# A change to a kernel

A Trainium2 kernel in raw Bass. Each change is traced through the code before it is run; then its result is given, and at the end why.

## The inputs

From the reference program:

~~~python
kernel_name = 'mk_gnn_resnorm_d4_gnn_r64_ac9b98'
~~~

The reference program's inputs, by name, type and shape:

~~~text
x: float32 [100000, 128]
src: int32 [25000]
dst: int32 [25000]
edge_type_9: int32 [25000]
L0_gnn_W: float32 [128, 128]
L0_gnn_gamma: float32 [128]
L0_gnn_beta: float32 [128]
L1_gnn_W: float32 [128, 128]
L1_gnn_attn_w: float32 [256]
L2_gnn_gamma: float32 [128]
L2_gnn_beta: float32 [128]
L2_gnn_W_self: float32 [128, 128]
L2_gnn_W_neigh: float32 [128, 128]
L2_gnn_b: float32 [128]
L3_gnn_W_msg: float32 [128, 128]
L3_gnn_b_msg: float32 [128]
L3_gnn_edge_embed: float32 [9, 128]
L3_gnn_W_ih: float32 [384, 128]
L3_gnn_W_hh: float32 [384, 128]
L3_gnn_b_ih: float32 [384]
L3_gnn_b_hh: float32 [384]
~~~

## The kernel

This version passes the check below. Parts that the changes do not touch are left out, as marked.

~~~python
from contextlib import ExitStack
import concourse.bass as bass
from concourse import mybir
F32 = mybir.dt.float32
I32 = mybir.dt.int32
BF16 = mybir.dt.bfloat16
ALU = mybir.AluOpType
ACT = mybir.ActivationFunctionType
AX = mybir.AxisListType.X
DS = bass.ds
P = 128
D = 128
# ... lines 13 to 18 left out
R = 4
class Phase:
    def __init__(self, steps, stages, rings, st, rg, base):
        self.steps, self.st, self.rg = steps, st, rg
        self.mult, self.dmas = dict(stages), dict(rings)
        self.base = {k: base.get(k, 0) for k in list(self.mult) + [(k, r) for k in self.dmas for r in range(R)]}
        for k, m in self.mult.items():
# ... lines 26 to 30 left out
    def done(self, name, g, k=None):
        m = self.mult[name]
        return self.st[name], g * m + (self.base[name] + (m if k is None else k))
# ... lines 34 to 36 left out
    def old(self, g, n=R):
        return not isinstance(g, int) or g >= n
class Steps:
    def __init__(self, sem, names):
        self.sem, self.names, self.k = sem, names.split(), 0
    def did(self, ins, name):
        assert self.names[self.k] == name, (self.names[self.k], name)
        self.k += 1
        ins.then_inc(self.sem, 1)
    def at(self, name):
        return self.sem, self.names.index(name) + 1
def pipeline(eng, steps, stages):
    lag = max(o for o, _ in stages)
    lo, hi = -(-(lag + R) // R) * R, steps // R * R
    for i in range(lo):
        for o, body in stages:
            if 0 <= i - o < steps:
                body(i - o, (i - o) % R)
    if hi > lo:
        with eng.Fori(lo // R, hi // R) as block:
            for k in range(R):
                for o, body in stages:
                    body(block * R + (k - o), (k - o) % R)
    for i in range(max(hi, lo), steps + lag):
        for o, body in stages:
            if 0 <= i - o < steps:
                body(i - o, (i - o) % R)
def gnn_program(nc, x, src, dst, etype, w0, gamma0, beta0, w1, attn, gamma2, beta2, w_self, w_neigh, b2,
                w_msg, b_msg, embed, w_ih, w_hh, b_ih, b_hh, out):
    N, E = x.shape[0], src.shape[0]
    T = -(-E // (8 * P)) * 8
    HT = T // 2
    NS = P * T
    BIG = 1 << 20
    W = 8
# ... lines 72 to 74 left out
    assert TAILP * W == N - (ND - 1) * BLK and T == 200
    C1N = ND // 2
    GS = T // 4
    ctx = ExitStack()
    with ctx:
        def sb(name, shape, dt=F32):
            return ctx.enter_context(nc.sbuf_tensor(name, shape, dt))
        def sem(name):
            return ctx.enter_context(nc.semaphore(name))
# ... lines 84 to 87 left out
        dst_d = nc.dram_tensor("dst_d", [NS], F32)
# ... lines 89 to 94 left out
        def nodes(t, g):
            if isinstance(g, int):
                return t[g * BLK:min(N, (g + 1) * BLK), :].rearrange("(p t) d -> p t d", t=W)
            return t[DS(g * BLK, BLK), :].rearrange("(p t) d -> p t d", t=W)
        def tiles(t, g, n):
            if isinstance(g, int):
                return t[:, g * n:(g + 1) * n]
            return t[:, DS(g * n, n)]
        S = sb("S", [P, T, D])
# ... lines 104 to 107 left out
        srci, dgi, sci = sb("srci", [P, T], I32), sb("dgi", [P, T], I32), sb("sci", [P, T], I32)
        dstc = sb("dstc", [P, T])
        dprev = sb("dprev", [P, T])
        lastc = sb("lastc", [P, T])
        typec = sb("typec", [P, T])
        rdeg, sS, sD, ew, mx = sb("rdeg", [P, T]), sb("sS", [P, T]), sb("sD", [P, T]), sb("ew", [P, T]), sb("mx", [P, T])
# ... lines 114 to 118 left out
        wa_b = sb("wa_b", [P, 2, D])
# ... lines 120 to 129 left out
        nwt, nwi = sb("nwt", [P, 2, W]), sb("nwi", [P, W], I32)
        epsc = sb("epsc", [P, 1])
        PS = ctx.enter_context(nc.psum_tensor("PS", [P, 8, 512], F32))
        def bank(b, n=1):
            return PS[:, b:b + n, :]
        def wide(b):
# ... lines 136 to 141 stand in the diff
            return col[:, k:k + n]
        G2, B2, BM, A1, A2, BIH, BHH, BR, BZ, CC, TM = 0, 1, 2, 3, 4, 5, 8, 11, 12, 13, 14
        st = {k: sem("s_" + k) for k in (
            "bn1 ag1 sq1 rc1 nm1 xn gm y bn2 ag2 sq2 rc2 nm2 ya apa tr ev h mm rel q r3 sq3 u tg eg tc ec "
            "g0 g1 sg0 sg1 th ot tn w nw ix so mk sm cv qq sdp").split()}
        rg = {k: [sem(f"{k}{r}") for r in range(R)] for k in "ldx ldg ldc sto st2 gat plc sct".split()}
        loaded, bounce = sem("loaded"), sem("bounce")
        pool_pass = sem("pool_pass")
        V = Steps(sem("dve_steps"),
                  "idf idx cen embc parts wcx oh sDv seqv e seqe exa rv")
        PEQ = Steps(sem("pe_steps"), "ids emb wcx sdv sdb ev mb")
        ACQ = Steps(sem("act_steps"), "exp rv")
        POOL = Steps(sem("pool_steps"), "consts ident")
        SEQ = Steps(sem("scan_steps"), "a0 a2 a5 b0 b2 c0 c2 c5")
        SPQ = sem("sp_steps")
# ... lines 157 to 160 left out
        GATHER, SUM = "gat:4 plc", "mk sm:4 cv:4"
        LN1, LN2 = "bn1 ag1 sq1 rc1 nm1", "ya bn2 ag2 sq2 rc2 nm2 apa"
        CS = "tr ev g0 g1 sg0 sg1 th ot tn:2 w:3 y bn2 ag2 nw:13 apa"
# ... lines 164 to 168 left out
        ph["L0"] = phase(T // W, LN1 + " xn gm y " + LN2 + " tr ev h rel sdp:2 so", "ldx ldg sto sct:8")
# ... lines 170 to 172 left out
        ph["L1"] = phase(T // W, "tr ev y so " + LN2, "ldx ldg sto sct:8")
# ... lines 174 to 176 left out
        ph["L2"] = phase(T // W, LN1 + " u tr ev tg eg y so " + LN2, "ldx ldg sto sct:8")
# ... lines 178 to 180 left out
        ph["L3"] = phase(GS, "tr tg tc ev eg ec g0 sg0 th ot tn:2 w:3 y bn2 ag2 nw:13 apa so", "ldx ldg ldc sct:4")
        def finish(eng, name, but=()):
            q = ph[name]
            for k, n in q.end.items():
                if k in but or (isinstance(k, tuple) and k[0] in but):
                    continue
                eng.wait_ge(rg[k[0]][k[1]] if isinstance(k, tuple) else st[k], n)
        def begins_after(eng, *names):
            for n in names:
                finish(eng, n)
# ... lines 191 to 197 stand in the diff
        def cring(r):
            return flat(BUF[:, 16:18, :])[:, r * 4 * CNT:(r + 1) * 4 * CNT].rearrange("p (t k) -> p t k", k=CNT)
        oh = flat(BUF[:, 96:112, :])[:, 0:T * CNT].rearrange("p (t k) -> p t k", k=CNT)
        def raw(k, n=1):
            return BUF[:, k:k + n, :]
        RI = flat(BUF[:, 0:8, :]).bitcast(I32).rearrange("p (q h d) -> p q h d", h=2, d=D)
# ... lines 204 to 208 left out
        def scr(k):
            return flat(BUF[:, 112 + 2 * k:114 + 2 * k, :])[:, 0:T]
# ... lines 211 to 218 left out
        def _(sp):
            sp.wait_ge(*POOL.at("consts"))
            def ids(k, v, a0):
# ... lines 222 to 228 left out
            ids(0, dst, 0)
            ids(1, dst, 1)
            ids(2, src, 0)
            ids(3, etype, 0)
# ... lines 233 to 245 left out
            sp.dma_start(gam_b[:, :], gamma0.rearrange("(o f) -> o f", o=1).to_broadcast([P, D])).then_inc(loaded, 16)
# ... lines 247 to 253 left out
            sp_pass = sem("sp_pass")
            def hold():
                sp.sem_inc(sp_pass, 1)
            def dense(name, load, store, lag):
                pipeline(sp, ph[name].steps, [(0, load), (lag, store)])
            def load_x(q, g, r, source, freed, first=X_):
                if q.old(g):
                    for k in freed:
                        sp.wait_ge(*q.done(k, g - R))
                        hold()
                ap = ring(first, r)
                if isinstance(g, int) and source.shape[0] < P:
                    ap = ap[0:source.shape[0]]
                sp.dma_start(ap, source).then_inc(rg["ldx"][r], 16)
            def store_nodes(q, g, r, table, first=O_, key="sto"):
                ap, dest = ring(first, r), table
# ... lines 270 to 276 left out
            def store(g, r):
                sp.wait_ge(*q.done("apa", g))
                hold()
                store_nodes(q, g, r, nodes(tab[1], g))
            dense("A", load, store, 6)
            def sums(name):
                q = ph[name]
                def load(g, r):
                    if q.old(g):
                        sp.wait_ge(*q.done("mk", g - R))
                        hold()
                    ids = dst_d[DS(g * 4 * D, 4 * D)] if not isinstance(g, int) else dst_d[g * 4 * D:(g + 1) * 4 * D]
                    sp.dma_start(flat(ring(DB_, r, 4)), ids.rearrange("(o f) -> o f", o=1).to_broadcast([P, 4 * D]))\
                        .then_inc(rg["ldg"][r], 16)
                def store(g, r):
                    if name in ("S1", "S2"):
                        sp.wait_ge(*q.done("qq", g))
                        hold()
                        sp.dma_start(tiles(slots(agg_d), g, 4), ring(QB_, r, 4)).then_inc(rg["sto"][r], 16)
                    else:
                        sp.wait_ge(*q.done("cv", g))
                        hold()
                        sp.dma_start(tiles(slots(agg_d), g, 4), osum(r)[:, :, 0:D]).then_inc(rg["sto"][r], 16)
                        if name == "S0":
                            sp.dma_start(tiles(slots(cnt_d), g, 4), osum(r)[:, :, D:]).then_inc(rg["sto"][r], 16)
                pipeline(sp, q.steps, [(0, load), (2, store)])
                finish(sp, name)
            def slot_phase(name, k, freed_x, freed_g, done, lag, w=W):
                q = ph[name]
                def load(g, r):
                    load_x(q, g, r, tiles(slots(xs[k]), g, W), freed_x)
                    if q.old(g):
                        for n in freed_g:
                            sp.wait_ge(*q.done(n, g - R))
                            hold()
                    sp.dma_start(ring(G_, r, W) if k else ring(G_, r, W), tiles(slots(agg_d), g, W))\
                        .then_inc(rg["ldg"][r], 16)
                def store(g, r):
                    for n in done:
                        sp.wait_ge(*q.done(n, g))
                        hold()
                    sp.dma_start(tiles(slots(xs[k + 1]), g, W), ring(O_, r)).then_inc(rg["sto"][r], 16)
                pipeline(sp, q.steps, [(0, load), (lag, store)])
# ... lines 320 to 327 left out
            def store2(g, r):
                sp.wait_ge(*q.done("xn", g))
                hold()
                store_nodes(q, g, r, nodes(tab[2], g), A_, "st2")
            def store3(g, r):
                sp.wait_ge(*q.done("apa", g))
                hold()
                store_nodes(q, g, r, nodes(tab[3], g))
            pipeline(sp, q.steps, [(0, load), (3, store2), (7, store3)])
# ... lines 337 to 346 left out
            with nc.allow_non_contiguous_dma(reason="a column of 128 values"):
                def across(tag):
                    bring(row_d[:], vb[:, T - 1:T] if tag == "b" else vb[:, 0:1], SEQ.at(f"{tag}0"))
# ... lines 350 to 355 left out
                bring(row2_d[:], dP[:, T - 1:T])
# ... lines 357 to 370 left out
            def last_layer(name, g0):
# ... lines 372 to 374 left out
                def store(g, r):
                    sp.wait_ge(*q.done("apa", g))
                    hold()
# ... lines 378 to 386 left out
            def load(g, r):
                if q.old(g):
                    sp.wait_ge(*q.done("y", g - R))
                    hold()
                sp.dma_start(ring(X_, r, 4), tiles(slots(xs[3]), g, 4)).then_inc(rg["ldx"][r], 16)
                if q.old(g):
                    sp.wait_ge(*q.done("tg", g - R))
                    hold()
                sp.dma_start(ring(G_, r, 4), tiles(slots(agg_d), g, 4)).then_inc(rg["ldg"][r], 16)
                if q.old(g):
                    sp.wait_ge(*q.done("tc", g - R))
                    hold()
                sp.dma_start(cring(r), tiles(slots(cnt_d), g, 4)).then_inc(rg["ldc"][r], 16)
            pipeline(sp, q.steps, [(0, load)])
            finish(sp, "L3")
        @block.gpsimd
        def _(pool):
            g_ = nc.gpsimd
            def hold():
                pool.sem_inc(pool_pass, 1)
# ... lines 407 to 418 left out
            def gather(name, index, table, dest):
                q = ph[name]
                def fetch(g, r):
                    if q.old(g):
                        pool.wait_ge(*q.moved("plc", g - R, r))
                        hold()
                    g_.tensor_copy(iring[:, r, :], tiles(index, g, 4)).then_inc(st["ix"], 1)
                    pool.wait_ge(*q.done("ix", g))
                    hold()
# ... lines 428 to 431 left out
                def place(g, r):
                    pool.wait_ge(*q.moved("gat", g, r))
                    hold()
                    g_.dma_start(tiles(dest, g, 4), gring[:, r, :, :]).then_inc(rg["plc"][r], 16)
                pipeline(pool, q.steps, [(0, fetch), (2, place)])
                finish(pool, name, ("ix",))
                hold()
            def scatter(name, table, n, done, lag):
                q = ph[name]
                def put(g, r):
                    if q.old(g):
                        pool.wait_ge(*q.moved("sct", g - R, r))
                        hold()
                    g_.tensor_copy(oring[:, r, 0:n], tiles(sci, g, n)).then_inc(st["so"], 1)
                    pool.wait_ge(*q.done("so", g))
                    hold()
                    for k in done:
                        pool.wait_ge(*q.done(k, g))
                        hold()
# ... lines 451 to 455 left out
                pipeline(pool, q.steps, [(0, put)])
                finish(pool, name)
                hold()
            pool.wait_ge(*V.at("idx"))
            gather("G0", srci, x, S)
# ... lines 461 to 463 left out
            gather("G1", srci, tab[1], S)
            finish(pool, "B")
            scatter("L1", tab[2], 8, ("apa",), 3)
            gather("G2", srci, tab[2], S)
            finish(pool, "C1")
            scatter("L2", tab[3], 8, ("apa",), 4)
            gather("G3", srci, tab[3], S)
# ... lines 471 to 479 left out
        def _(dve):
            v = nc.vector
            own = sem("dve_own")
            dpass = sem("dve_pass")
            cnt = 0
            def hold():
                dve.sem_inc(dpass, 1)
# ... lines 487 to 497 left out
            do(v.scalar_tensor_tensor(RF[0:HT, 5], RF[0:HT, 0], float(-BIG), RF[0:HT, 4], ALU.add, ALU.mult))
            step(v.tensor_scalar(RF[0:HT, 5], RF[0:HT, 5], float(BIG), None, ALU.add), "idf")
            dve.wait_ge(*PEQ.at("ids"))
            do(v.tensor_copy(dstc[:, :], PS[:, 0, 0:T]))
            do(v.tensor_copy(srci[:, :], PS[:, 2, 0:T]))
            do(v.tensor_scalar(typec[:, :], PS[:, 3, 0:T], 0.0, float(TYPES - 1), ALU.max, ALU.min))
            do(v.tensor_copy(lastc[:, :], PS[:, 4, 0:T]))
            do(v.tensor_copy(sci[:, :], PS[:, 5, 0:T]))
            step(v.tensor_scalar(dgi[:, :], dstc[:, :], 0.0, None, ALU.max), "idx")
            dve.wait_ge(*POOL.at("ident"))
            do(v.memset(dprev[:, :], -1.0))
            do(v.tensor_scalar(dprev[:, 1:T], dstc[:, 0:T - 1], 1.0, e127[:, 0:1], ALU.add, ALU.mult))
            do(v.tensor_scalar(dprev[:, 1:T], dprev[:, 1:T], -1.0, None, ALU.add))
            do(v.tensor_scalar(cen[:, :], ident[:, :], -1.0 / D, None, ALU.add))
            do(v.tensor_scalar(raw(R_AA)[:, 0, :], onesf[:, :], c(A1), None, ALU.mult))
            do(v.tensor_scalar(raw(R_AA + 1)[:, 0, :], onesf[:, :], c(A2), None, ALU.mult))
            do(v.tensor_scalar(raw(R_GWS)[:, 0, :], raw(R_WS)[:, 0, :], c(G2), None, ALU.mult))
            do(v.tensor_scalar(raw(R_GWN)[:, 0, :], raw(R_WN)[:, 0, :], c(G2), None, ALU.mult))
            do(v.tensor_tensor(c(BR), c(BIH), c(BHH), ALU.add))
            step(v.tensor_tensor(c(BZ), c(BIH + 1), c(BHH + 1), ALU.add), "cen")
# ... lines 518 to 522 left out
            step(v.tensor_scalar(raw(R_EMBT)[:, 0, 0:TYPES], PS[:, 4, 0:TYPES], c(BM), None, ALU.add), "embc")
# ... lines 524 to 526 left out
            do(v.tensor_copy(flat(wa_b), PS[:, 6, 0:2 * D]))
            do(v.tensor_tensor(bias_r[:, 1, :], PS[0:1, 7, 0:D], row[:, 0, :], ALU.add))
            do(v.tensor_tensor(bias_r[:, 2, :], PS[0:1, 7, D:2 * D], bias_r[:, 1, :], ALU.add))
# ... lines 530 to 539 left out
                def f(g, r):
                    if q.old(g, 1):
                        dve.wait_ge(*q.done(name.replace("bn", "ag"), g - 1))
                    for n in needs:
                        dve.wait_ge(*n(g, r))
                    src_ = source(r)
                    n_ = src_.shape[1]
                    for j in range(n_):
                        ins = v.bn_stats(stats[:, j, :], src_[:, j, :])
                    ins.then_inc(st[name], 1)
                return f
            def ag_stage(q, name, after, stats, mv, n=W):
                def f(g, r):
                    dve.wait_ge(*q.done(after, g))
                    hold()
                    for j in range(n):
                        ins = v.bn_aggr(mv[:, r, j, :], stats[:, j, :])
                    ins.then_inc(st[name], 1)
                return f
            def rc_stage(q, name, after, root, inv):
                def f(g, r):
                    dve.wait_ge(*q.done(after, g))
                    v.reciprocal(inv[:, r, :], root[:, r, :]).then_inc(st[name], 1)
                return f
            def nm_stage(q, name, after, mv, inv, nm):
                def f(g, r):
                    dve.wait_ge(*q.done(after, g))
                    v.scalar_tensor_tensor(nm[:, r, :], mv[:, r, :, 0], -1.0, inv[:, r, :], ALU.mult, ALU.mult)\
                        .then_inc(st[name], 1)
                return f
            def ya_stage(q, source, terms, *needs):
                def f(g, r):
                    for n in needs:
                        dve.wait_ge(*n(g, r))
                    dve.wait_ge(*q.done("y", g))
                    v.tensor_tensor(source(r), source(r), terms(r), ALU.add).then_inc(st["ya"], 1)
# ... lines 576 to 578 left out
            def bc(t, r, n=W):
                return t[:, r, 0:n].unsqueeze(2).to_broadcast([P, n, D])
            def first_layer(name):
# ... lines 582 to 586 left out
                def relu(g, r):
# ... lines 588 to 591 left out
                    v.scalar_tensor_tensor(H(r), wide(6), 0.0, ring(X_, r), ALU.max, ALU.add).then_inc(st["rel"], 1)
                def gamma(g, r):
                    dve.wait_ge(*q.done("xn", g))
                    v.tensor_tensor(XN(r), XN(r), gam_b[:, :].unsqueeze(1).to_broadcast([P, W, D]), ALU.mult)\
                        .then_inc(st["gm"], 1)
                prod = gring[:, 0:2, :, :].rearrange("p a b d -> p (a b) d")
                def sdots(g, r):
# ... lines 599 to 601 left out
                    v.tensor_tensor(prod, ring(O_, r), wa_b[:, 1, :].unsqueeze(1).to_broadcast([P, W, D]),
                                    ALU.mult).then_inc(st["sdp"], 1)
                    dve.wait_ge(*q.done("sdp", g, 1))
                    hold()
                    v.tensor_reduce(tiles(sD, g, W), prod, AX, ALU.add).then_inc(st["sdp"], 1)
                bn1 = bn_stage(q, "bn1", st1, H if slot else (lambda r: ring(X_, r)),
                               (lambda g, r: q.done("rel", g)) if slot else (lambda g, r: q.moved("ldx", g, r)))
                bn2 = bn_stage(q, "bn2", st2, ybank(0), lambda g, r: q.done("ya", g))
                stages = ([(1, relu)] if slot else []) + [
# ... lines 611 to 613 left out
                    (2 + o, gamma),
                    (1 + o, nm_stage(q, "nm1", "rc1", mv1, rs1, nm1)),
                    (3 + o, nm_stage(q, "nm2", "rc2", mv2, rs2, nm2)),
                    (o, ag_stage(q, "ag1", "bn1", st1, mv1)),
                    (2 + o, ya_stage(q, ybank(0), XN, lambda g, r: q.done("gm", g))),
                    (2 + o, bn2),
# ... lines 620 to 625 stand in the diff
                    dve.wait_ge(*q.moved("ldg", g, r))
# ... lines 627 to 639 stand in the diff
                    if name == "S0":
                        hold()
                        v.reciprocal(tiles(rdeg, g, 4), osum(r)[:, :, D + TYPES]).then_inc(st["qq"], 1)
                        return
                    if name == "S1":
                        v.tensor_scalar(nm1[:, r, 0:4], osum(r)[:, :, D], 1e-6, None, ALU.max).then_inc(st["qq"], 1)
# ... lines 646 to 649 left out
                    else:
                        by = tiles(rdeg, g, 4).unsqueeze(2).to_broadcast([P, 4, D])
                    if q.old(g):
                        dve.wait_ge(*q.moved("sto", g - R, r))
                    v.tensor_tensor(ring(QB_, r, 4), osum(r)[:, :, 0:D], by, ALU.mult).then_inc(st["qq"], 1)
                pipeline(dve, q.steps, [(0, match)] + ([(1, scale)] if name != "S3" else []))
# ... lines 656 to 658 left out
            for k in range(TYPES):
                do(v.tensor_scalar(oh[:, :, k], typec[:, :], float(k), None, ALU.is_equal))
# ... lines 661 to 665 left out
            def q0(g, r):
                dve.wait_ge(*q.done("rc1", g))
                v.tensor_tensor(rs3[:, r, :], rs1[:, r, :], rs1[:, r, :], ALU.mult).then_inc(st["q"], 1)
            def q1(g, r):
                dve.wait_ge(*q.done("q", g, 1))
                v.tensor_tensor(rs3[:, r, :], rs3[:, r, :], mv1[:, r, :, 1], ALU.mult).then_inc(st["q"], 1)
            def u(g, r):
# ... lines 673 to 676 left out
                v.tensor_tensor(ring(A3_, r % 2), ring(A_, r), bc(rs3, r), ALU.mult).then_inc(st["u"], 1)
            pipeline(dve, q.steps, [
                (0, bn_stage(q, "bn1", st1, lambda r: ring(X_, r), lambda g, r: q.moved("ldx", g, r))),
# ... lines 680 to 685 left out
                (2, u),
                (1, q1),
                (4, ya_stage(q, ybank(2), lambda r: ring(A_, r))),
                (0, ag_stage(q, "ag1", "bn1", st1, mv1)),
                (4, bn_stage(q, "bn2", st2, ybank(2), lambda g, r: q.done("ya", g))),
                (4, ag_stage(q, "ag2", "bn2", st2, mv2))])
# ... lines 692 to 706 stand in the diff
            dve.wait_ge(SPQ, 5)
            do(v.tensor_tensor(penF[:, 1:T], dP[:, 1:T], dP[:, 0:T - 1], ALU.is_equal))
            do(v.tensor_scalar(penF[:, 1:T], penF[:, 1:T], -1.0, NEG, ALU.add, ALU.mult))
            do(v.memset(penF[:, 0:1], -NEG))
            do(v.tensor_copy(penB[:, 0:T - 1], penF[:, 1:T]))
            do(v.memset(penB[:, T - 1:T], -NEG))
            rw = lambda k: row[:, k, :]
            do(v.memset(rw(6), -NEG))
            do(v.tensor_tensor(row[:, 6, 1:P], row[:, 4, 1:P], row[:, 5, 0:P - 1], ALU.is_equal))
            do(v.tensor_scalar(row[:, 6, 1:P], row[:, 6, 1:P], -1.0, NEG, ALU.add, ALU.mult))
            do(v.tensor_tensor(rw(7), rw(4), rw(5), ALU.is_equal))
            do(v.tensor_scalar(rw(7), rw(7), -1.0, NEG, ALU.add, ALU.mult))
            do(v.tensor_tensor(rw(4), rw(7), rw(6), ALU.add))
            do(v.memset(rw(5), -NEG))
            do(v.tensor_tensor(row[:, 5, 0:P - 1], row[:, 7, 0:P - 1], row[:, 6, 1:P], ALU.add))
            do(v.memset(rw(3), -NEG))
            def scan(dst_, pen, val, back):
                if back:
                    return v.tensor_tensor_scan(dst_[:, ::-1], pen[:, ::-1], val[:, ::-1], -NEG, ALU.add, ALU.max)
                return v.tensor_tensor_scan(dst_, pen, val, -NEG, ALU.add, ALU.max)
            def spread(tag, back, first):
                pen = penB if back else penF
                step(scan(vb, pen, va, back), tag + "0", SEQ)
                dve.wait_ge(SPQ, first + 2)
                do(scan(rw(2), rw(5) if back else rw(4), rw(1), back))
                if back:
                    do(v.memset(row[:, 3, P - 1:P], -NEG))
                    step(v.tensor_tensor(row[:, 3, 0:P - 1], row[:, 2, 1:P], row[:, 6, 1:P], ALU.add), tag + "2", SEQ)
                else:
                    do(v.memset(row[:, 3, 0:1], -NEG))
                    step(v.tensor_tensor(row[:, 3, 1:P], row[:, 2, 0:P - 1], row[:, 6, 1:P], ALU.add), tag + "2", SEQ)
                dve.wait_ge(SPQ, first + 4)
                at = slice(T - 1, T) if back else slice(0, 1)
# ... lines 740 to 746 left out
            do(v.tensor_tensor(sS[:, :], sS[:, :], PS[:, 1, 0:T], ALU.add))
            step(v.scalar_tensor_tensor(sS[:, :], sS[:, :], SLOPE, sS[:, :], ALU.mult, ALU.max), "e")
# ... lines 749 to 755 left out
            step(v.tensor_tensor(ew[:, :], sS[:, :], PS[:, 3, 0:T], ALU.subtract), "exa")
# ... lines 757 to 759 left out
            pipeline(dve, q.steps, [
                (2, rc_stage(q, "rc2", "sq2", sd2, rs2)),
                (2, nm_stage(q, "nm2", "rc2", mv2, rs2, nm2)),
                (1, ya_stage(q, ybank(2), lambda r: ring(X_, r), lambda g, r: q.moved("ldx", g, r))),
# ... lines 764 to 766 left out
            def newton(q, k, g, r, n):
                if k:
                    dve.wait_ge(*q.done("nw", g, k))
# ... lines 770 to 772 left out
                if k == 0:
                    ins = v.tensor_scalar(vv, mv2[:, r, 0:n, 1], EPS, None, ALU.add)
                elif k == 1:
                    ins = v.tensor_scalar(nwi[:, 0:n], vv.bitcast(I32), 1, None, ALU.logical_shift_right)
                elif k == 2:
                    ins = v.tensor_scalar(yy.bitcast(I32), nwi[:, 0:n], -1.0, MAGIC, ALU.mult, ALU.add)
                elif k == 12:
                    ins = v.scalar_tensor_tensor(nm2[:, r, 0:n], mv2[:, r, 0:n, 0], -1.0, yy, ALU.mult, ALU.mult)
                elif k % 3 == 0:
                    ins = v.tensor_tensor(tt, yy, yy, ALU.mult)
                elif k % 3 == 1:
                    ins = v.scalar_tensor_tensor(tt, tt, -0.5, vv, ALU.mult, ALU.mult)
                else:
                    ins = v.scalar_tensor_tensor(yy, tt, 1.5, yy, ALU.add, ALU.mult)
                ins.then_inc(st["nw"], 1)
            def gated(name):
# ... lines 789 to 793 left out
                def y(g, r):
# ... lines 795 to 798 left out
                    v.tensor_tensor(Y(r), source, ring(X_, r, n), ALU.add).then_inc(st["y"], 1)
                def w(k):
                    def f(g, r):
                        dve.wait_ge(*(q.done("w", g, k) if k else q.done("th", g)))
                        if k == 0:
                            ins = v.tensor_tensor(XT(r), XT(r), RN(r), ALU.subtract)
                        elif k == 1:
                            ins = v.tensor_tensor(XT(r), XT(r), Z(r), ALU.mult)
                        else:
                            ins = v.tensor_tensor(XT(r), XT(r), RN(r), ALU.add)
                        ins.then_inc(st["w"], 1)
                    return f
                def tn(h):
                    def f(g, r):
                        dve.wait_ge(*q.done(f"sg{h}", g))
                        a = flat(RN(r))[:, 512 * h:512 * (h + 1)]
                        v.scalar_tensor_tensor(a, PS[:, 6 if slot else 4 + 3 * h, :], c(BHH + 2), a, ALU.add, ALU.mult)\
                            .then_inc(st["tn"], 1)
                    return f
                def tn_in(g, r):
                    dve.wait_ge(*q.done("tn", g, 1))
                    v.tensor_tensor(flat(RN(r)), flat(RN(r)), PS[:, 7, :], ALU.add).then_inc(st["tn"], 1)
                def nw(*ks):
                    def f(g, r):
                        for k in ks:
                            if q.old(g) and k == 2:
                                dve.wait_ge(*q.done("apa", g - R))
                            newton(q, k, g, r, n)
# ... lines 827 to 833 stand in the diff
            gated("C1")
            finish(dve, "G2")
            vsq = sem("vsq")
            def row_var(g, r):
                if q.old(g, 1):
                    dve.wait_ge(vsq, g * 3)
                    hold()
                for j in range(W):
                    one = S[:, DS(g * W + j, 1), :] if not isinstance(g, int) else S[:, g * W + j:g * W + j + 1, :]
                    ins = v.bn_stats(st1[:, j, :], one.rearrange("p o d -> p (o d)"))
                ins.then_inc(vsq, 1)
                dve.wait_ge(vsq, g * 3 + 1)
                hold()
# ... lines 847 to 850 left out
                hold()
                v.tensor_scalar(tiles(mx, g, W), mv1[:, 0, :, 1], EPS, None, ALU.add).then_inc(vsq, 1)
            pipeline(dve, T // W, [(0, row_var)])
            dve.wait_ge(vsq, 3 * (T // W))
            hold()
# ... lines 856 to 860 left out
            pipeline(dve, q.steps, [
                (0, bn_stage(q, "bn1", st1, lambda r: ring(X_, r), lambda g, r: q.moved("ldx", g, r))),
# ... lines 863 to 866 left out
                (3, ya_stage(q, ybank(2), lambda r: ring(X_, r))),
# ... lines 868 to 876 left out
        def _(pe):
# ... lines 878 to 883 left out
            PEQ.did(ins, "ids")
# ... lines 885 to 892 left out
            def mm(o, a, b, start=True, stop=True):
                return te.matmul(o, a, b, start=start, stop=stop)
            mm(PS[:, 5, 0:D], cen[:, :], raw(R_GWS)[:, 0, :])
            mm(PS[:, 5, D:2 * D], cen[:, :], raw(R_GWN)[:, 0, :])
            pe.wait_ge(*V.at("embc"))
            for k in range(2):
                mm(PS[:, 6, k * D:(k + 1) * D], raw(R_AA + k)[:, 0, :], raw(R_W1T)[:, 0, :])
            mm(PS[0:1, 7, 0:D], c(B2), raw(R_WS)[:, 0, :])
            mm(PS[0:1, 7, D:2 * D], c(B2), raw(R_WN)[:, 0, :])
            mm(PS[:, 0, 0:3 * D], raw(R_WM)[:, 0, :], flat(raw(R_WIHT, 3)))
            PEQ.did(mm(PS[0:TYPES, 1, 0:3 * D], raw(R_EMBT)[:, 0, 0:TYPES], flat(raw(R_WIHT, 3))), "wcx")
# ... lines 904 to 909 left out
            def total(b, terms, bias):
                for h in range(2):
                    if bias is not None:
                        mm(wide(b)[:, 4 * h:4 * h + 4, :], ones3[:, :], bias3[:, bias:bias + 1, :].to_broadcast([3, 4, D]),
                           True, False)
                    for j in range(4 * h, 4 * h + 4):
                        for k, (left, right) in enumerate(terms):
                            ins = mm(wide(b)[:, j, :], left[:, j, :], right[:, :], bias is None and k == 0,
                                     k == len(terms) - 1 and (bias is None or j == 4 * h + 3))
                return ins
            def first_layer(name):
# ... lines 921 to 923 left out
                base_rows = lambda r: ring(X_, r)
# ... lines 925 to 929 left out
                def h(g, r):
# ... lines 931 to 933 left out
                    for j in range(W):
                        ins = mm(wide(6)[:, j, :], ring(A2_, r % 2)[:, j, :], w0T[:, :])
                    ins.then_inc(st["h"], 1)
                def y(g, r):
# ... lines 938 to 941 left out
                    for hh in range(2):
                        yo = wide(b)[:, 4 * hh:4 * hh + 4, :]
                        mm(yo, ident[:, :], base_rows(r)[:, 4 * hh:4 * hh + 4, :], True, False)
                        ins = mm(yo, ones3[:, :], bias3[:, 0:1, :].to_broadcast([3, 4, D]), False, True)
                    ins.then_inc(st["y"], 1)
                pipeline(pe, q.steps, ([(0, tr), (1, h)] if slot else []) + [(1 + o, y)])
# ... lines 948 to 976 stand in the diff
            pe.wait_ge(*V.at("oh"))
            sums("S0", lambda t_: t_(oh).rearrange("p o d -> p (o d)"), D + CNT)
            first_layer("L0")
            q = ph["B"]
            def trB(g, r):
                pe.wait_ge(*q.done("u", g))
# ... lines 983 to 990 left out
            pipeline(pe, q.steps, [(3, yB), (2, trB)])
# ... lines 992 to 1005 left out
            to_rows(PS[0:HT, 2, :], sS, "ev")
# ... lines 1007 to 1010 left out
            sums("S1", lambda t_: onesf[:, 0:1], D + 1)
# ... lines 1012 to 1021 left out
                total(2 + 2 * (r % 2), [(ring(A2_, r % 2), w1s)], None).then_inc(st["y"], 1)
            pipeline(pe, q.steps, [(0, trG), (0, y1)])
            finish(pe, "L1")
            def gated(name):
                q = ph[name]
                slot = name == "L3"
                n = 4 if slot else W
                XT, RN, Z, Y = gated_rings(slot)
                def ot(g, r):
                    pe.wait_ge(*q.done("w", g))
                    if slot:
                        if q.old(g, 1):
                            pe.wait_ge(*q.done("y", g - 1))
                        turn(PS[:, 3, :].rearrange("p (t d) -> p t d", d=D), XT(r), n).then_inc(st["ot"], 1)
                        return
                    if isinstance(g, int):
                        pe.wait_ge(*q.done("ev", min(g + 2, q.steps - 1)))
                    else:
                        pe.wait_ge(*q.done("ev", g + 2))
                    turn(wide(0), XT(r), n).then_inc(st["ot"], 1)
                def tr(g, r):
                    pe.wait_ge(*q.moved("ldx", g, r))
                    if q.old(g, 3):
# ... lines 1045 to 1047 left out
                    turn(wide(0), ring(X_, r), n).then_inc(st["tr"], 1)
                def gates(h):
                    def f(g, r):
                        pe.wait_ge(*q.done("ev", g))
                        if q.old(g, 1):
                            pe.wait_ge(*q.done(f"sg{h}", g - 1))
                            pe.wait_ge(*q.done("tn", g - 1, h + 1))
                        for k in range(3):
                            ins = mm(PS[:, 2 + 3 * h + k, :], whT[:, k * D:(k + 1) * D],
                                     flat(XT(r))[:, 512 * h:512 * (h + 1)])
                        ins.then_inc(st[f"g{h}"], 1)
                    return f
                def slot_turns(g, r):
# ... lines 1061 to 1065 left out
                    turn(PS[:, 0, :].rearrange("p (t d) -> p t d", d=D), ring(X_, r, 4), 4).then_inc(st["tr"], 1)
# ... lines 1067 to 1072 left out
                def slot_gates(g, r):
# ... lines 1074 to 1079 left out
                    for k in range(3):
                        a = slice(k * D, (k + 1) * D)
                        mm(PS[:, 4 + k, :], whT[:, a], flat(XT(r)), True, k == 2)
                        b = 4 + k if k < 2 else 7
                        mm(PS[:, b, :], wcT[:, a], gt, k == 2, False)
                        ins = mm(PS[:, b, :], wcE[:, a], ct, False, True)
                    ins.then_inc(st["g0"], 1)
                if slot:
                    pipeline(pe, q.steps, [(3, ot), (1, slot_gates), (0, slot_turns)])
                else:
                    pipeline(pe, q.steps, [(3, ot), (1, gates(0)), (0, tr), (1, gates(1))])
# ... lines 1091 to 1111 left out
            pipeline(pe, q.steps, [(1, turns), (2, y2)])
# ... lines 1113 to 1118 left out
        def _(act):
# ... lines 1120 to 1122 left out
                def f(g, r):
                    act.wait_ge(*q.done(after, g))
                    s.activation(out_[:, r, :], source(r), ACT.Sqrt, bias=epsc[:, :]).then_inc(st[name], 1)
                return f
            def apply_stage(q, source, first=0, n=W, stored=True, scatters=False, extra=(), after="nm2"):
                def f(g, r):
                    act.wait_ge(*q.done(after, g))
                    if q.old(g):
                        if stored:
                            act.wait_ge(*q.moved("sto", g - R, r))
                        if scatters:
                            act.wait_ge(*q.moved("sct", g - R, r))
                        for k in extra:
                            act.wait_ge(*q.done(k, g - R))
                    for j in range(first, n):
                        ins = s.activation(ring(O_, r, n)[:, j, :], source(r)[:, j, :], ACT.Identity,
                                           bias=nm2[:, r, j:j + 1], scale=rs2[:, r, j:j + 1])
                    ins.then_inc(st["apa"], 1)
# ... lines 1141 to 1143 left out
            def copy(q, name, after, dest, source, reuse, n):
                def f(g, r):
                    act.wait_ge(*q.done(after, g))
                    if q.old(g, n):
                        act.wait_ge(*q.done(reuse, g - n))
                    s.activation(dest(r), source, ACT.Copy).then_inc(st[name], 1)
# ... lines 1150 to 1157 left out
            def first_layer(name):
# ... lines 1159 to 1161 left out
                rows_ = (lambda r: ring(A3_, r % 2)) if slot else (lambda r: ring(X_, r))
# ... lines 1163 to 1171 left out
                pipeline(act, q.steps, stages)
                finish(act, name)
            def sums(name, width=D):
                q = ph[name]
                def one(g, r):
                    if q.old(g):
                        if "sto" in q.dmas:
# ... lines 1179 to 1187 stand in the diff
            sums("S0", D + CNT)
            first_layer("L0")
            q = ph["B"]
            def x2(g, r):
                act.wait_ge(*q.done("nm1", g))
                if q.old(g):
                    act.wait_ge(*q.moved("st2", g - R, r))
                    act.wait_ge(*q.done("ya", g - R))
                rows_by(ring(A_, r), ring(X_, r), g, r, "xn")
            pipeline(act, q.steps, [
# ... lines 1198 to 1209 left out
            pipeline(act, q.steps, [
# ... lines 1211 to 1214 left out
            def gated(name):
# ... lines 1216 to 1219 left out
                def th(g, r):
                    act.wait_ge(*q.done("tn", g))
                    s.activation(flat(RN(r)), flat(RN(r)), ACT.Tanh, bias=c(BIH + 2)).then_inc(st["th"], 1)
                def sg(h):
                    def f(g, r):
                        act.wait_ge(*q.done(f"g{h}", g))
                        if q.old(g, 2):
                            act.wait_ge(*q.done("w", g - 2))
                        b = 4 if slot else 2 + 3 * h
                        a = slice(512 * h, 512 * (h + 1))
                        s.activation(flat(RN(r))[:, a], PS[:, b, :], ACT.Sigmoid, bias=c(BR))
                        s.activation(flat(Z(r))[:, a], PS[:, b + 1, :], ACT.Sigmoid, bias=c(BZ)).then_inc(st[f"sg{h}"], 1)
                    return f
# ... lines 1233 to 1245 stand in the diff
            gated("C1")
            act.wait_ge(*V.at("rv"))
            ACQ.did(s.activation(ew[:, :], sD[:, :], ACT.Sqrt), "rv")
            sums("S2")
            q = ph["L2"]
            def u2(g, r):
# ... lines 1252 to 1254 left out
                rows_by(ring(A_, r % 2), ring(X_, r), g, r, "u")
            pipeline(act, q.steps, [
# ... lines 1257 to 1285 left out
~~~

## The check

Each version is built for the chip and then run in the instruction-level simulator with its race detector on. The run must end, and the outputs must be finite and agree with the reference within bounds. A version can fail by a data race, a semaphore race, a deadlock, NaN or inf, wrong values, a read of memory that it has not written, or a refusal by the build. The simulator fills memory that was never written with NaN and refuses most reads of bytes that still belong to an earlier tile.

## Change 1, to the kernel above

~~~diff
--- before.py
+++ after.py
@@ -136,6 +136,8 @@
             return PS[:, b:b + 2, :].rearrange("p b (t d) -> p (b t) d", d=D)
         def ring(first, r, w=W):
             return BUF[:, first + r * w:first + (r + 1) * w, :]
+        def bank_of(r, j):
+            return 4 * (r % 2) + j
         def flat(t):
             return t.rearrange("p a b -> p (a b)")
         def c(k, n=1):
@@ -191,7 +193,7 @@
         X_, O_, A_ = 0, 32, 64
         A2_, A3_, A4_, A5_ = 80, 96, 112, 128
         G_ = 112
-        MM_, MC_, DB_, OB_, QB_ = 0, 16, 32, 48, 72
+        MM_, MC_, DB_, OB_, QB_, MX_ = 0, 16, 32, 48, 72, 88
         def osum(r):
             return flat(BUF[:, OB_:OB_ + 24, :])[:, r * 4 * (D + CNT):(r + 1) * 4 * (D + CNT)].rearrange(
                 "p (t d) -> p t d", d=D + CNT)
@@ -620,6 +622,8 @@
                     (2 + o, ag_stage(q, "ag2", "bn2", st2, mv2))] + ([(4 + o, sdots)] if slot else [])
                 pipeline(dve, q.steps, stages)
                 finish(dve, name)
+            def column(t, g, j):
+                return t[:, DS(g * 4 + j, 1)] if not isinstance(g, int) else t[:, g * 4 + j:g * 4 + j + 1]
             def sums(name, weight=None):
                 q = ph[name]
                 def match(g, r):
@@ -627,13 +631,16 @@
                     if q.old(g):
                         dve.wait_ge(*q.done("sm", g - R))
                     for j in range(4):
-                        one = lambda t: t[:, DS(g * 4 + j, 1)] if not isinstance(g, int) else t[:, g * 4 + j:g * 4 + j + 1]
+                        first = j - j % 2
                         ids = ring(DB_, r, 4)[:, j, :]
-                        if weight is None:
-                            v.tensor_scalar(ring(MM_, r, 4)[:, j, :], ids, one(dstc), None, ALU.is_equal)
-                        else:
-                            v.tensor_scalar(ring(MM_, r, 4)[:, j, :], ids, one(dstc), one(weight), ALU.is_equal, ALU.mult)
-                        ins = v.tensor_scalar(ring(MC_, r, 4)[:, j, :], ids, one(dprev), None, ALU.is_equal)
+                        for o, of in [(ring(MM_, r, 4)[:, j, :], j)] + ([(ring(MX_, r, 2)[:, j // 2, :], first)]
+                                                                        if j % 2 else []):
+                            if weight is None:
+                                v.tensor_scalar(o, ids, column(dstc, g, of), None, ALU.is_equal)
+                            else:
+                                v.tensor_scalar(o, ids, column(dstc, g, of), column(weight, g, of),
+                                                ALU.is_equal, ALU.mult)
+                        ins = v.tensor_scalar(ring(MC_, r, 4)[:, j, :], ids, column(dprev, g, first), None, ALU.is_equal)
                     ins.then_inc(st["mk"], 1)
                 def scale(g, r):
                     dve.wait_ge(*q.done("cv", g))
@@ -692,15 +699,19 @@
             finish(dve, "B")
             finish(dve, "G1")
             ssq = sem("ssq")
+            dsum = sem("dsum")
+            def prods(g, r):
+                if q.old(g, 2):
+                    dve.wait_ge(dsum, g - 1)
+                v.tensor_tensor(ring(X_, r % 2), tiles(S, g, W), wa_b[:, 0, :].unsqueeze(1).to_broadcast([P, W, D]),
+                                ALU.mult).then_inc(ssq, 1)
             def dots(g, r):
-                v.tensor_tensor(ring(X_, 0), tiles(S, g, W), wa_b[:, 0, :].unsqueeze(1).to_broadcast([P, W, D]),
-                                ALU.mult).then_inc(ssq, 1)
-                dve.wait_ge(ssq, g * 2 + 1)
+                dve.wait_ge(ssq, g + 1)
                 hold()
-                v.tensor_reduce(tiles(sS, g, W), ring(X_, 0), AX, ALU.add).then_inc(ssq, 1)
-                dve.wait_ge(ssq, g * 2 + 2)
-                hold()
-            pipeline(dve, T // W, [(0, dots)])
+                v.tensor_reduce(tiles(sS, g, W), ring(X_, r % 2), AX, ALU.add).then_inc(dsum, 1)
+            pipeline(dve, T // W, [(0, prods), (1, dots)])
+            dve.wait_ge(dsum, T // W)
+            hold()
             do(v.tensor_tensor(sD[:, :], sD[:, :], lastc[:, :], ALU.mult))
             do(v.tensor_scalar(mx[:, :], lastc[:, :], -1.0, NEG, ALU.add, ALU.mult))
             step(v.tensor_tensor(sD[:, :], sD[:, :], mx[:, :], ALU.add), "sDv")
@@ -827,7 +838,7 @@
                     return f
                 bn = bn_stage(q, "bn2", st2, Y, lambda g, r: q.done("y", g))
                 pipeline(dve, q.steps, [
-                    (3, y), (4, nw(0)), (2, w(0)), (4, nw(1)), (2, w(1)), (4, nw(2)), (2, w(2)), (4, nw(3)),
+                    (4, nw(0)), (2, w(0)), (4, nw(1)), (2, w(1)), (4, nw(2)), (2, w(2)), (4, nw(3)), (3, y),
                     (1, tn(0)), (4, nw(4)), (1, tn_in if slot else tn(1)), (4, nw(5)),
                     (3, bn), (4, nw(6, 7, 8, 9, 10, 11, 12)), (3, ag_stage(q, "ag2", "bn2", st2, mv2, n))])
                 finish(dve, name)
@@ -948,29 +959,35 @@
                 finish(pe, name)
             def sums(name, more=None, width=D):
                 q = ph[name]
-                def product(g, r, j):
-                    k = g * 4 + j
-                    t_ = (lambda a: a[:, DS(k, 1)]) if not isinstance(g, int) else (lambda a: a[:, k:k + 1])
-                    m = ring(MM_, r, 4)[:, j, :]
-                    mm(PS[:, j, 0:D], m, t_(S).rearrange("p o d -> p (o d)"), True, False)
-                    if more is not None:
-                        mm(PS[:, j, D:width], m, more(t_), False, False)
-                def carry(g, r, j):
-                    if j or not isinstance(g, int) or g:
-                        pe.wait_ge(*q.done("cv", g, j))
-                    last_ = osum(r)[:, j - 1, 0:width] if j else osum((r - 1) % R)[:, 3, 0:width]
-                    mm(PS[:, j, 0:width], ring(MC_, r, 4)[:, j, :], last_, False, True).then_inc(st["sm"], 1)
-                def one(g, r):
-                    pe.wait_ge(*q.done("mk", g))
-                    if q.old(g, 1):
-                        pe.wait_ge(*q.done("cv", g - 1, 3))
-                    product(g, r, 0)
-                    product(g, r, 1)
-                    for j in range(4):
-                        carry(g, r, j)
-                        if j < 2:
-                            product(g, r, j + 2)
-                pipeline(pe, q.steps, [(0, one)])
+                def products(k):
+                    def f(g, r):
+                        if k == 0:
+                            pe.wait_ge(*q.done("mk", g))
+                        if q.old(g, 2):
+                            pe.wait_ge(*q.done("cv", g - 2))
+                        for j in (2 * k, 2 * k + 1):
+                            for m, of in [(ring(MM_, r, 4)[:, j, :], j)] + ([(ring(MX_, r, 2)[:, k, :], j - 1)]
+                                                                            if j % 2 else []):
+                                n = g * 4 + of
+                                t_ = (lambda a: a[:, DS(n, 1)]) if not isinstance(g, int) else (lambda a: a[:, n:n + 1])
+                                mm(PS[:, bank_of(r, j), 0:D], m, t_(S).rearrange("p o d -> p (o d)"), of == j, False)
+                                if more is not None:
+                                    mm(PS[:, bank_of(r, j), D:width], m, more(t_), False, False)
+                    return f
+                def carries(k):
+                    def f(g, r):
+                        if k:
+                            pe.wait_ge(*q.done("cv", g, 1))
+                            last_ = osum(r)[:, 1, 0:width]
+                        else:
+                            if q.old(g, 1):
+                                pe.wait_ge(*q.done("cv", g - 1, 3))
+                            last_ = osum((r - 1) % R)[:, 3, 0:width]
+                        for j in (2 * k + 1, 2 * k):
+                            mm(PS[:, bank_of(r, j), 0:width], ring(MC_, r, 4)[:, j, :], last_, False, True)\
+                                .then_inc(st["sm"], 1)
+                    return f
+                pipeline(pe, q.steps, [(0, products(0)), (1, carries(1)), (0, products(1)), (0, carries(0))])
                 finish(pe, name)
             first_layer("A")
             finish(pe, "G0")
@@ -1179,9 +1196,10 @@
                             act.wait_ge(*q.moved("sto", g - R, r))
                         if "qq" in q.mult:
                             act.wait_ge(*q.done("qq", g - R))
-                    for j in range(4):
-                        act.wait_ge(*q.done("sm", g, j + 1))
-                        s.activation(osum(r)[:, j, 0:width], PS[:, j, 0:width], ACT.Copy).then_inc(st["cv"], 1)
+                    for k, j in enumerate((1, 0, 3, 2)):
+                        act.wait_ge(*q.done("sm", g, k + 1))
+                        s.activation(osum(r)[:, j, 0:width], PS[:, bank_of(r, j), 0:width], ACT.Copy)\
+                            .then_inc(st["cv"], 1)
                 pipeline(act, q.steps, [(0, one)])
                 finish(act, name)
             first_layer("A")
@@ -1233,13 +1251,13 @@
                 last_ = apply_stage(q, Y, 0, n, stored=not slot, scatters=slot, after="nw")
                 if slot:
                     pipeline(act, q.steps, [
-                        (5, last_), (2, th), (1, sg(0)),
+                        (2, th), (5, last_), (1, sg(0)),
                         (0, copy(q, "ev", "tr", lambda r: flat(XT(r)), PS[:, 0, :], "ot", R)),
                         (0, copy(q, "eg", "tg", lambda r: flat(ring(64, r % 2, 4)), PS[:, 1, :], "g0", 2)),
                         (0, copy(q, "ec", "tc", lambda r: flat(ring(20, r % 2, 4))[0:CNT], PS[0:CNT, 2, :], "g0", 2))])
                 else:
                     pipeline(act, q.steps, [
-                        (5, last_), (2, th), (1, sg(0)),
+                        (2, th), (5, last_), (1, sg(0)),
                         (0, copy(q, "ev", "tr", lambda r: XT(r), wide(0), "ot", R)),
                         (1, sg(1))])
                 finish(act, name)
~~~

### Trace

**Step 1. Hunks.**
- H1 adds `bank_of(r, j) = 4*(r%2)+j`, so PSUM banks 0 to 7.
- H2 adds `MX_ = 88`, a BUF region.
- H3 adds `column(t, g, j)`. `match` now writes MM, a new MX for odd j, and MC with `dprev` of the pair's first tile.
- H4 splits `dots` into `prods` and `dots`, over ssq, the new dsum, and X_ slots 0 and 1.
- H5 moves DVE `y` behind `nw(3)` in `gated`.
- H6 rewrites PE `sums` as products(0), carries(1) at lag 1, products(1), carries(0). It touches sm, cv and the banks.
- H7 makes the ACT copies run in order 1, 0, 3, 2 from `bank_of`.
- H8 puts ACT `th` before `last_`, twice.

**Step 2. MX space.** `ring(MX_, r, 2)` covers 88+2r to 90+2r, so r=3 ends at 96. QB_ is 72 + 16 = 88 and `oh` starts at 96. OB_ is 48 to 72. There is no overlap. Rows 88 to 96 belonged to A_ and A2_ in the neighbouring phases. The starting waits of `match` are partly left out, but the same function already writes rows 0 to 32, and `finish(dve, "B")` and `finish(dve, name)` wait for whole earlier phases.

**Step 3. Is the pair algebra right?** `dprev` is nonzero-coded only on partition 127: `(dst+1)*e127-1`, which is -1 elsewhere. Tile j=1 of a group gets MM_1·S_1, MX·S_0 with `ids_1 == dstc[:, 0]`, and MC with `dprev[:, 0]`, applied to row 127 of the tile before the pair. A segment reaching back past tile 0 has its running total in that row, so nothing is lost. A segment starting in tile 0 is covered by MX and does not match `dprev[:, 0]`, so nothing is counted twice. Sorted ids are what the old carry also needs. The weight column uses `first` for MX, which belongs to S_{j-1}. For pair 1, tile 3 uses `dprev` of tile 2 and `osum(r)[:, 1]`. That is consistent.

**Step 4. Padding and the first trip.** At g=0, `last_` is osum(3)[:, 3], the same bytes the old j=0 carry read; j=1 now reads them too. Their initial fill is not printed, but an unwritten or NaN value there would already have reached tile 0. The coefficients are zero for ids of 0 or more, since `dprev[:, 0]` is -1. If pad ids are -1 they match many partitions, as before, and the chain is now half as long, so growth is smaller.

**Step 5. Accumulation flags.** For odd j the order is own product with `of == j` True, `more` with False, MX with start False, `more` again, and carry False with stop True. The Trainium skill's PSUM page says the first flag clears the written bits of the whole bank over the quadrants, so columns D:width are overwritten first and added to afterwards. The largest width is D+CNT, well under 512. Each j has its own bank, so no start clears another open group.

**Step 6. sm and cv by number.** PE step 0: products(0)(0), products(1)(0), carries(0)(0), which increments sm for j=1 then j=0. Step 1: products(0)(1), carries(1)(0) for j=3 then j=2, products(1)(1), carries(0)(1). The sm order for each g is 1, 0, 3, 2, equal to ACT's `enumerate((1, 0, 3, 2))`. `done("cv", g, 1)` therefore means tile 1 is copied, and `done("cv", g-1, 3)` means tile 3 is copied. Both match the `last_` they guard.

**Step 7. Bank reuse.** Could products(0)(g) write a bank ACT still reads? Group g uses the set of g-2, and `pe.wait_ge(*q.done("cv", g - 2))` needs all four copies. The other set is the one ACT reads for g-1. Within a group a bank's last matmul carries the increment ACT waits on, so no same-bank pair overlaps. Banks 4 to 7 in earlier phases are closed by `finish(pe, name)`. Between B and S1 the visible readers of PSUM are DVE reads before "exa", behind which mk comes. Some PE lines there are left out.

**Step 8. SBUF reuse.** `match(g)` waits for all four sm of g-4, the last being carries(1)(g-4), issued after every product of that group. The TensorE page says matmuls complete in program order, so MM, MX and MC are free. mk rides on the last MC write, behind the MX write on a FIFO engine. ACT overwrites osum(r)[3] only after an sm of g+4, behind carries(0)(g+1).

**Step 9. Deadlock in sums.** PE step i needs mk(i), then carries(1)(i-1) supplies the copies that `scale(i-1)` awaits. DVE runs `match(i)` before `scale(i-1)`, so mk(i) does not depend on it. SP step i issues load(i) before store(i-2), and the store needs PE step i-1 only. At i=50 PE runs only carries(1)(49), releasing cv(49). Loop bounds: lag 1 gives lo=8, hi=48, and the tail is 48 to 50. The negative offset at k=0 gives r=3 and block*4-1, which is right.

**Step 10. prods and dots.** There are 25 trips. `prods(2)` waits dsum ≥ 1, which is reduce(0), the last reader of slot 0. `dots(g)` waits ssq ≥ g+1, and `prods(g)` was issued a step earlier. One engine makes all increments. The parity of r equals that of g as R=4. The end waits dsum ≥ 25. Rows 8 to 16 of BUF are new here, and B is finished; SP's loads for S1 go to DB_ at 32. The removed second wait is replaced by the dsum waits. Does `prods` need a `hold()`? `ya_stage` waits and then computes without one, so a bare wait is an accepted form.

**Step 11. Moved y and th.** PE tr(i) presumably waits y(i-3); lines 1045-1047 are left out. DVE step i now runs w(i-2) first, which needs th(i-2). ACT issues that first in step i, and it needs tn(i-2) from DVE step i-1. That rests on sg1(i-2) in ACT step i-1, fed by PE step i-1. Nothing that DVE step i runs up to `y(i-3)` needs PE's tr(i), so there is no cycle. nw(2)(i-4) waits apa(i-8), long issued. `last_(i-5)` needs nw(i-5), finished in DVE step i-1. In L3 ot(i-3) waits w(i-3) and y(i-4), both from DVE step i-1. `bn` still follows y and waits on it.

**Step 12. Aliasing after the move.** Could th(i-2), now ahead of `last_(i-5)`, damage what that reads? th works in place on RN(i-2), which sg had already written a step earlier, before `last_(i-5)` in both orders. No new exposure appears. The rings of `gated_rings` are left out.

**Step 13. Operand rules.** `column` gives [P, 1] fp32 scalars as before, and MX has the form of MM as a stationary operand. The new indices stay inside T, since `first` never exceeds j.

**Step 14. Weighing.** No fault was followed to an end. The riskiest new access is the write to the alternating banks, closed by the wait on `done("cv", g - 2)`; next is the permuted sm order, which ACT's tuple matches. The remaining risk is in unseen lines that may use banks 4 to 7 or BUF rows 88 to 96. The forecast is a pass.

Verdict before the run: it passes the check (chance of passing: 88 in 100).

### Result

The version failed with a data race.

~~~text
PsumBankConflict: PSUM bank conflict (core 0): PE WRITE(PS) and the earlier DVE READ(PS) both use PSUM bank 0, partitions 0-31, and nothing orders them: the earlier instruction is DVE instruction #12198 and engine PE is only synchronized with DVE instructions through #12196.
Prior Instruction I-11747 : DVE TensorTensor wait:S[s_apa]>=291 out=[dt.float32@BUF_set+12288:[[18432, 128], [1, 1024]]] in=[dt.float32@PS_set:[[4096, 128], [1, 1024]], dt.float32@BUF_set+2048:[[18432, 128], [1, 1024]]] op=AluOpType.add  update:S[s_y]++1
Current Instruction I-18626 :  PE Matmult wait:S[s_ev]>=197 out=[dt.float32@PS_set:[[4096, 128], [1, 128]]] in=[dt.float32@ident_set:[[128, 128], [1, 128]], dt.float32@BUF_set+11264:[[18432, 128], [1, 128]]] start_tensor_calc=True stop_tensor_calc=True is_transpose=True tile_size=(128, 128) tile_position=(0, 0) 
~~~

## Trying a fix

PE's transpose reads BUF row 88 (11264/128) and writes bank 0. That fits `ot` in gated C1 with r=3. DVE #12198 is `y` with r=2: it reads `wide(0)` and X row 16. Moving `y` behind `w(2)` and `nw(3)` set the fault off. Before, `w(g)` also proved `y(g-1)`; now it stops at #12196, likely `w(2)`. In earlier trips `tr(g+2)`, which likely waits for `y(g-1)`, covers it. In the tail `min(g + 2, q.steps - 1)` repeats the last `ev`, likely the 197, and no new `tr` runs, so `ot` of the last two groups lacks that cover. A repair must order `ot(g)` after `y(g-1)`. The slot branch has this wait; sharing it keeps the new DVE order. No other printed place shows the slip.

~~~diff
--- before.py
+++ after.py
@@ -1047,7 +1047,7 @@
                 def ot(g, r):
                     pe.wait_ge(*q.done("w", g))
+                    if q.old(g, 1):
+                        pe.wait_ge(*q.done("y", g - 1))
                     if slot:
-                        if q.old(g, 1):
-                            pe.wait_ge(*q.done("y", g - 1))
                         turn(PS[:, 3, :].rearrange("p (t d) -> p t d", d=D), XT(r), n).then_inc(st["ot"], 1)
                         return
~~~

Every `ot(g)` now follows the last DVE read of `wide(0)`, tail included. No cycle appears: in PE step i the wait asks for `y(i-4)`, from DVE step i-1, which needs `ot(i-4)` and likely `apa(i-6)`, both from the step before. All `y` increments come from DVE in order, so the count is sound. L3 keeps the same waits. The remaining risk is a second fault in S2, L2, S3 or L3, which this one may have hidden; a pass is the likelier end. Chance of passing: 86 in 100.

The patched version passed the check.

The run confirms that the shared `y(g - 1)` wait orders `ot(g)` behind the read; it was not run on a chip. That the tail alone was exposed rests on the left-out lines of `tr`, so the run does not show it. The patch is a real ordering and a cure. The overlap of `ot(g)` with `y(g-1)` that it forbids in C1 is the conflict itself. The try says that all `y` increments come from DVE; that holds in C1 and L3, while in other phases, such as L1, PE makes them, and the base count takes those in. Putting `(3, y)` back first would also mend it, but would undo that hunk.

## Why change 1 failed

A wait on one DVE stage also covers the DVE stages issued before it. With `(3, y)` first in the list, `y(g-1)` preceded `w(g)` in DVE step g+2, so `ot`'s wait on w protected the PSUM source of `y` without naming it. On a chip the transpose can overwrite bank 0 before `y` reads it, and the Trainium skill's PSUM page says that simultaneous access by two engines to one bank and quadrant raises `PSUM_COLLISION` and corrupts reads.

The trace in hindsight. The forecast went wrong at step 11. It tested the moved `y` for deadlock, and for L3 it noted that `ot(i-3)` waits for `w(i-3)` and `y(i-4)`. It did not ask whether C1 had the same protection, although the `y` wait stands inside `if slot:`. Step 12 looked at aliasing only for RN under the moved `th`, not at the PSUM source that `y` reads.

The printed code was enough to raise the question: `pe.wait_ge(*q.done("w", g))`, the lags of `w(2)` and `y`, and `turn(wide(0), XT(r), n)`. The lines that set the `source` of `y` are left out; the message supplies the bank. The cap `min(g + 2, q.steps - 1)` shows why the ev wait is weaker in the last trips: with S steps, it names only ev(S-1) for both ot(S-2) and ot(S-1).

Step 14 placed the main risk in the `sums` banks; the message does not concern them, and the patched version passed with them as they were.

To carry over. When a stage moves within one engine's pipeline step, list the waits by other engines that covered its reads and writes only through its place before another stage. Check every branch (`slot` and not) and the last trips, where a `min` caps a wait.
